# A change to a kernel

A Trainium2 kernel in raw Bass. Each change is traced through the code before it is run; then its result is given, and at the end why.

## The inputs

The reference program's inputs, by name, type and shape:

~~~text
x: float32 [2, 2048, 512]
ctx_2048: float32 [2, 128, 1024]
mask_S_fk1: float32 [2048]
mask_S_fk0: float32 [2048]
L0_xattn_Wq: float32 [512, 1024]
L0_xattn_Wk: float32 [1024, 1024]
L0_xattn_Wv: float32 [1024, 1024]
L0_xattn_Wo: float32 [1024, 512]
L0_xattn_bo: float32 [512]
L0_xattn_token_indices_A: int32 [2]
L0_xattn_token_indices_B: int32 [2]
L1_xattn_Wq: float32 [512, 1024]
L1_xattn_Wk: float32 [1024, 1024]
L1_xattn_Wv: float32 [1024, 1024]
L1_xattn_Wo: float32 [1024, 512]
L1_xattn_bo: float32 [512]
L1_xattn_token_indices_A: int32 [2]
L1_xattn_token_indices_B: int32 [2]
~~~

## The kernel

This version passes the check below.

~~~python
from contextlib import ExitStack
import concourse.bass as bass
from concourse import mybir
F32 = mybir.dt.float32
F32R = mybir.dt.float32r
I32 = mybir.dt.int32
ALU = mybir.AluOpType
ACT = mybir.ActivationFunctionType
AX_X = mybir.AxisListType.X
P = 128
LAYERS = 2
SUPPRESS = 20.0
def two_cross_attentions(nc, xT, ctxT, masks, Wk, Wv, Wq, Wo, bo, idx, yT):
    C, ROWS = xT.shape
    CT, BT = ctxT.shape
    HW = masks.shape[1]
    INNER = Wk.shape[2]
    B = ROWS // HW
    T = BT // B
    NI = idx.shape[1] // (2 * LAYERS)
    D = 64
    H = INNER // D
    PAIRS = H // 2
    Q = 512
    NCH = ROWS // Q
    CPB = HW // Q
    TOTAL = LAYERS * NCH
    XT = C // P
    KTL = CT // P
    NB = Q // P
    SCALE = float(D) ** -0.5
    SUP = 64
    MRW = 96
    AHEAD = 2
    NORM = 5
    assert T == P and PAIRS == 8 and XT == 4 and NB == 4 and NCH == 8 and B == 2
    km_d = nc.dram_tensor("km_d", (LAYERS * B, P, H * T), F32, kind="Internal").ap()
    kt_d = nc.dram_tensor("kt_d", (LAYERS * B, P, H * T), F32, kind="Internal").ap()
    v_d = nc.dram_tensor("v_d", (LAYERS * B, T, INNER), F32, kind="Internal").ap()
    sup_d = nc.dram_tensor("sup_d", (4, HW), F32, kind="Internal").ap()
    x1_d = nc.dram_tensor("x1_d", (C, ROWS), F32, kind="Internal").ap()
    with ExitStack() as ctx:
        def sb(name, shape, dt):
            return ctx.enter_context(nc.sbuf_tensor(name, shape, dt))
        def sem(name):
            return ctx.enter_context(nc.semaphore(name))
        wq_hi = sb("wq_hi", [P, PAIRS, XT, P], F32R)
        wq_lo = sb("wq_lo", [P, PAIRS, XT, P], F32R)
        wo_hi = sb("wo_hi", [P, 2, XT, 4, P], F32R)
        wo_lo = sb("wo_lo", [P, 2, XT, 4, P], F32R)
        km = sb("km", [P, H, T], F32R)
        kt = sb("kt", [P, H, T], F32R)
        v = sb("v", [P, INNER], F32)
        x_f = sb("x_f", [P, XT, Q], F32)
        x_hi = sb("x_hi", [P, XT, Q], F32R)
        x_lo = sb("x_lo", [P, XT, Q], F32R)
        qe = sb("qe", [P, 2, 2, Q], F32R)
        qt = sb("qt", [P, 2, 2, Q], F32R)
        probs = sb("probs", [P, 4, 2, Q], F32)
        o_f = sb("o_f", [P, 4, Q], F32)
        o_hi = sb("o_hi", [P, 8, Q], F32R)
        o_lo = sb("o_lo", [P, 8, Q], F32R)
        res = sb("res", [P, XT, Q], F32)
        w_st = sb("w_st", [P, 2, 4, P], F32)
        rec = sb("rec", [P, Q], F32)
        rec_hi = sb("rec_hi", [P, Q], F32R)
        rec_lo = sb("rec_lo", [P, Q], F32R)
        sup_c = sb("sup_c", [P, Q], F32R)
        mneg = sb("mneg", [P, 2, NB, 32], F32)
        ident = sb("ident", [P, P], F32)
        rsel = sb("rsel", [P, 4, P], F32R)
        ssel = sb("ssel", [P, 2, 32], F32)
        bo_s = sb("bo_s", [P, LAYERS, XT], F32)
        c_f = x_f[:, :, :].rearrange("p a (b n) -> p (a b) n", n=BT)
        c_hi = x_hi[:, :, :].rearrange("p a (b n) -> p (a b) n", n=BT)
        c_lo = x_lo[:, :, :].rearrange("p a (b n) -> p (a b) n", n=BT)
        stage = [res[:, 0:2, :], res[:, 2:4, :], o_f[:, 0:2, :], o_f[:, 2:4, :]]
        stage = [s.rearrange("p a b -> p (a b)") for s in stage]
        s_hi = [o_hi[:, 2 * i:2 * i + 2, :].rearrange("p a b -> p (a b)") for i in range(4)]
        s_lo = [o_lo[:, 2 * i:2 * i + 2, :].rearrange("p a b -> p (a b)") for i in range(4)]
        k_hi = qt[:, :, :, :].rearrange("p a b n -> p (a b n)")
        k_lo = qe[:, :, :, :].rearrange("p a b n -> p (a b n)")
        v_s = probs[:, 0:2, :, :].rearrange("p b n c -> p b (n c)")
        tok = rec
        ind = probs[:, 2, :, :].rearrange("p a n -> p (a n)")
        ind_a, ind_b, ind_n = (ind[:, i * T:(i + 1) * T] for i in range(3))
        idx_f = ind[:, 3 * T:3 * T + 2 * LAYERS * NI]
        idx_w = ind[:, 3 * T + 32:3 * T + 32 + 2 * LAYERS * NI]
        row_s = ind[:, 3 * T + 64:3 * T + 128]
        ints = probs[:, 3, 0, :].bitcast(I32)
        ext = sup_c[:, :].rearrange("p (l a t) -> p l a t", l=LAYERS, a=2)
        MR = 2 * HW // P
        m_f, m_hi, m_lo = w_st[0:MR, 0, 0, :], rec_hi[0:MR, 0:P], rec_lo[0:MR, 0:P]
        banks = [ctx.enter_context(nc.psum_tensor(f"bank{i}", [P, 512], F32)) for i in range(8)]
        q_ps, bc_ps, out_ps = banks[0], banks[2], banks[3]
        lg_ps = [banks[4], banks[5]]
        mx_ps = [banks[1], lg_ps[1]]
        pv_ps, sum_ps = banks[6], banks[7]
        c_in = sem("c_in")
        c_split = sem("c_split")
        w_in = [sem(f"w_in{i}") for i in range(4)]
        w_hi_done = sem("w_hi_done")
        w_lo_done = sem("w_lo_done")
        w_used = sem("w_used")
        k_hi_done = sem("k_hi_done")
        k_lo_done = sem("k_lo_done")
        k_out = sem("k_out")
        v_done = sem("v_done")
        v_out = sem("v_out")
        consts = sem("consts")
        pool_c = sem("pool_c")
        small_in = sem("small_in")
        sup_out = sem("sup_out")
        ext_out = sem("ext_out")
        x_in = sem("x_in")
        x_hi_done = sem("x_hi_done")
        x_lo_done = sem("x_lo_done")
        sup_in = sem("sup_in")
        km_in = [sem(f"km_in{i}") for i in range(2)]
        kt_in = [sem(f"kt_in{i}") for i in range(2)]
        v_in = [sem(f"v_in{i}") for i in range(2)]
        q_done = sem("q_done")
        qhi_done = sem("qhi_done")
        qlo_done = sem("qlo_done")
        qdup_done = sem("qdup_done")
        mz_done = sem("mz_done")
        mx_done = sem("mx_done")
        mred_done = sem("mred_done")
        mt_done = sem("mt_done")
        mrow_done = sem("mrow_done")
        lg_done = sem("lg_done")
        p_done = sem("p_done")
        pv_done = sem("pv_done")
        sum_done = sem("sum_done")
        oun_done = sem("oun_done")
        rec_raw = sem("rec_raw")
        rec_h = sem("rec_h")
        rec_done = sem("rec_done")
        bc_done = sem("bc_done")
        on_done = sem("on_done")
        oh_done = sem("oh_done")
        o_done = sem("o_done")
        out_done = sem("out_done")
        res_done = sem("res_done")
        r_in = [sem(f"r_in{i}") for i in range(XT)]
        y_out = [sem(f"y_out{i}") for i in range(XT)]
        sl_in = [sem("wq_sl_in"), sem("wo_sl_in")]
        sl_hi = [sem("wq_sl_hi"), sem("wo_sl_hi")]
        sl_lo = [sem("wq_sl_lo"), sem("wo_sl_lo")]
        block = ctx.enter_context(nc.Block())
        W_TILES = 2 * KTL
        KV = LAYERS * W_TILES
        K_STORES = 3 * 2 * B
        EXTRA = 8
        BIAS_STEPS = 4
        DVE_CONSTS = BIAS_STEPS + 5 + 8 + 24 + LAYERS * (2 * (1 + 2 * NI) + 2 + 4)
        POOL_CONSTS = 10
        def need(eng, s, count):
            if not isinstance(count, int) or count > 0:
                eng.wait_ge(s, count)
        def pair(g, s, off):
            i = s + off
            dg, i = i // PAIRS, i % PAIRS
            c = g + dg
            if isinstance(c, int) and not 0 <= c < TOTAL:
                return None
            return c * PAIRS + i, c, i
        def chunks(eng, step):
            for s in (6, 7):
                step(-1, s, 0)
            for layer in range(LAYERS):
                g0 = layer * NCH
                alone = range(2) if layer == 0 else range(g0, g0 + 1)
                for g in alone:
                    for s in range(PAIRS):
                        step(g, s, layer)
                with eng.Fori(alone[-1] + 1, g0 + NCH - 1) as g:
                    for s in range(PAIRS):
                        step(g, s, layer)
                for s in range(PAIRS):
                    step(g0 + NCH - 1, s, layer)
            for s in range(PAIRS):
                step(TOTAL, s, LAYERS - 1)
        def layer_of(g, layer):
            return g // NCH if isinstance(g, int) else layer
        @block.sync
        def _(sp):
            sp.dma_start(c_f, ctxT.rearrange("(k p) n -> p k n", p=P)).then_inc(c_in, 16)
            def w_load(w, l):
                need(sp, w_lo_done, l * W_TILES + w - 3)
                kk = w % KTL
                src = (Wk if w < KTL else Wv)[l, kk * P:(kk + 1) * P, :]
                sp.dma_start(stage[w % 4], src).then_inc(w_in[w % 4], 16)
            def layer_loads(l, first):
                for w in range(W_TILES):
                    w_load(w, l)
                    if w == 1 and first:
                        sp.dma_start(m_f, masks.rearrange("a (r n) -> (a r) n", n=P)).then_inc(small_in, 16)
                        sp.dma_start(ints[:, 0:2 * LAYERS * NI],
                                     idx.partition_broadcast(P)).then_inc(small_in, 16)
                        sp.dma_start(bo_s[:, :, :], bo.rearrange("p (l t) -> p l t", t=XT)).then_inc(small_in, 16)
                    if w == W_TILES - 4:
                        need(sp, k_hi_done, 4 * (l + 1))
                        need(sp, k_lo_done, 4 * (l + 1))
                        for part, dst, row in ((k_hi, km_d, 0), (k_lo, kt_d, 0), (k_hi, kt_d, D)):
                            src = part.bitcast(F32).rearrange("p (m b t) -> p m b t", m=PAIRS, b=B)
                            for b in range(B):
                                rows = dst[l * B + b, row:row + D, :].rearrange("d (m h t) -> d m h t", h=2, t=T)
                                for h in range(2):
                                    sp.dma_start(rows[:, :, h, :], src[h * D:(h + 1) * D, :, b, :]).then_inc(k_out, 16)
            layer_loads(0, True)
            layer_loads(1, False)
            for j in range(8):
                need(sp, w_lo_done, KV + j - 3)
                if j < 4:
                    src, dst = Wq[0, j * P:(j + 1) * P, :], stage[j % 4]
                else:
                    src = Wo[0, (j - 4) * 2 * P:(j - 3) * 2 * P, :].rearrange("(a p) n -> p a n", p=P)
                    dst = stage[j % 4].rearrange("p (a n) -> p a n", a=2)
                sp.dma_start(dst, src).then_inc(w_in[j % 4], 16)
            sp.wait_ge(consts, BIAS_STEPS)
            for i, part in enumerate((m_hi, m_lo)):
                for a in range(2):
                    sp.dma_start(sup_d[2 * a + i, :].rearrange("(r n) -> r n", n=P),
                                 part[a * MR // 2:(a + 1) * MR // 2, :].bitcast(F32)).then_inc(sup_out, 16)
            def index(value):
                return value if isinstance(value, int) else sp.snap(value)
            def load_x(c, layer):
                need(sp, x_lo_done, XT * c)
                src = xT if layer == 0 else x1_d
                if layer:
                    for t in range(XT):
                        sp.wait_ge(y_out[t], 16 * (c - NCH + 1))
                col = (c - layer * NCH) * Q
                sp.dma_start(x_f[:, :, :], src[:, bass.ds(col, Q)].rearrange("(t p) n -> p t n", p=P)).then_inc(x_in, 16)
            def load_sup(c):
                at = index(c % CPB)
                need(sp, mz_done, 2 * PAIRS * c)
                sp.dma_start(sup_c[SUP:SUP + 4, :].bitcast(F32), sup_d[:, bass.ds(at * Q, Q)]).then_inc(sup_in, 16)
            def load_k(c, half):
                lb = index(c // CPB)
                need(sp, lg_done, 2 * (PAIRS * (c - 1) + 4 * (half + 1)))
                hs = slice(half * 8 * T, (half + 1) * 8 * T)
                dst = km[:, half * 8:half * 8 + 8, :].rearrange("p h t -> p (h t)").bitcast(F32)
                if isinstance(c, int) and c == 0:
                    sp.dma_start(dst[SUP:P, :], km_d[lb, SUP:P, hs]).then_inc(km_in[half], 16)
                else:
                    sp.dma_start(dst[SUP:SUP + 4, :], km_d[lb, SUP:SUP + 4, hs]).then_inc(km_in[half], 16)
                sp.dma_start(dst[0:D, :], km_d[lb, 0:D, hs]).then_inc(km_in[half], 16)
                sp.dma_start(kt[:, half * 8:half * 8 + 8, :].rearrange("p h t -> p (h t)").bitcast(F32),
                             kt_d[lb, :, hs]).then_inc(kt_in[half], 16)
            def load_v(c, half):
                lb = index(c // CPB)
                need(sp, pv_done, PAIRS * (c - 1) + 4 * (half + 1))
                cs = slice(half * 512, (half + 1) * 512)
                sp.dma_start(v[:, cs], v_d[lb, :, cs]).then_inc(v_in[half], 16)
            def load_res(c, t, layer):
                need(sp, y_out[t], 16 * c)
                src = xT if layer == 0 else x1_d
                sp.dma_start(res[:, t, :], src[t * P:(t + 1) * P, bass.ds((c - layer * NCH + 1) * Q - Q, Q)]).then_inc(r_in[t], 16)
            sp.wait_ge(c_split, 4)
            load_x(0, 0)
            sp.wait_ge(k_out, 16 * K_STORES * LAYERS)
            sp.wait_ge(ext_out, 16 * LAYERS * B)
            load_k(0, 0)
            load_k(0, 1)
            sp.wait_ge(v_out, 16 * B * LAYERS)
            load_v(0, 0)
            load_v(0, 1)
            sp.wait_ge(sup_out, 16 * 4)
            sp.wait_ge(pool_c, POOL_CONSTS)
            load_sup(0)
            sp.wait_ge(w_lo_done, KV + EXTRA)
            def step(g, s, layer):
                inside = not isinstance(g, int)
                nxt = inside or g + 1 < TOTAL
                here = inside or 0 <= g < TOTAL
                before = inside or g >= 1
                if here and nxt:
                    if s == 0:
                        load_x(g + 1, layer_of(g + 1, layer))
                    if s == 5:
                        load_sup(g + 1)
                    if s == 4:
                        load_k(g + 1, 0)
                    if s == 5:
                        load_v(g + 1, 0)
                if here and before:
                    if s == 0:
                        load_k(g, 1)
                    if s == 1:
                        load_v(g, 1)
                if before and s == 0:
                    load_res(g - 1, XT - 1, layer_of(g - 1, layer))
                if here and s >= 5:
                    load_res(g, s - 5, layer_of(g, layer))
                if here and isinstance(g, int):
                    if g == NCH - 1:
                        need(sp, sl_lo[0], s)
                        sp.dma_start(w_st[:, 0, :, :], Wq[1, :, s * P:(s + 1) * P].rearrange("(k p) n -> p k n", p=P))\
                          .then_inc(sl_in[0], 16)
                    if g == NCH:
                        need(sp, sl_lo[1], s)
                        hf, t = s // 4, s % 4
                        src = Wo[1, hf * 4 * P:(hf + 1) * 4 * P, t * P:(t + 1) * P]
                        sp.dma_start(w_st[:, 1, :, :], src.rearrange("(k p) n -> p k n", p=P)).then_inc(sl_in[1], 16)
                if before and s >= 4:
                    t, c, lc = s - 4, g - 1, layer_of(g - 1, layer)
                    dst = yT if lc == LAYERS - 1 else x1_d
                    sp.wait_ge(res_done, PAIRS * c + s + 1)
                    sp.dma_start(dst[t * P:(t + 1) * P, bass.ds((c - lc * NCH + 1) * Q - Q, Q)], res[:, t, :]).then_inc(y_out[t], 16)
            chunks(sp, step)
            for t in range(XT):
                sp.wait_ge(y_out[t], 16 * TOTAL)
        @block.tensor
        def _(pe):
            pe.wait_ge(c_split, 4)
            for l in range(LAYERS):
                for w in range(W_TILES):
                    n, kk, sl = l * W_TILES + w, w % KTL, w % 4
                    pe.wait_ge(w_lo_done, n + 1)
                    parts = ((s_hi[sl], c_hi), (s_lo[sl], c_hi), (s_hi[sl], c_lo))
                    if w < KTL:
                        if w == 0 and l:
                            pe.wait_ge(k_lo_done, 4 * l)
                        for m in range(PAIRS):
                            for i, (wt, cx) in enumerate(parts):
                                mm = pe.matmul(banks[m // 2][:, (m % 2) * BT:(m % 2 + 1) * BT],
                                               wt[:, m * P:(m + 1) * P], cx[:, kk, :],
                                               start=(kk == 0 and i == 0 and m % 2 == 0),
                                               stop=(kk == KTL - 1 and i == 2), skip_group_check=True)
                    else:
                        if w == KTL and l:
                            pe.wait_ge(v_done, 4 * l)
                        for b in range(B):
                            for nh in range(2):
                                for i, (wt, cx) in enumerate(parts):
                                    mm = pe.matmul(banks[4 + 2 * b + nh][:, :], cx[:, kk, b * T:(b + 1) * T],
                                                   wt[:, nh * 512:(nh + 1) * 512],
                                                   start=(kk == 0 and i == 0), stop=(kk == KTL - 1 and i == 2))
                    mm.then_inc(w_used, 1)
            pe.wait_ge(k_lo_done, 4 * LAYERS)
            pe.wait_ge(v_done, 4 * LAYERS)
            pe.wait_ge(w_lo_done, KV + EXTRA)
            pe.wait_ge(consts, DVE_CONSTS)
            pe.wait_ge(pool_c, POOL_CONSTS)
            def logits(k, c, i):
                if i % 4 == 0:
                    pe.wait_ge(kt_in[i // 4], 16 * (c + 1))
                pe.wait_ge(qdup_done, k + 1)
                for h in range(2):
                    pe.wait_ge(qlo_done, 2 * k + h + 1)
                    pe.wait_ge(mrow_done, 2 * k + h + 1)
                    need(pe, p_done, 2 * k + h - 1)
                    hd = 2 * i + h
                    pe.matmul(lg_ps[h][:, :], km[:, hd, :], qe[:, i % 2, h, :], start=True, stop=False)
                    pe.matmul(lg_ps[h][:, :], kt[:, hd, :], qt[:, i % 2, h, :], start=False, stop=True)\
                      .then_inc(lg_done, 1)
            def spread(k, c, i):
                if i % 4 == 0:
                    pe.wait_ge(rec_done, 2 * c + i // 4 + 1)
                need(pe, on_done, k)
                pe.matmul(bc_ps[:, :], rsel[:, i % 4, :], rec_hi[:, :], start=True, stop=False)
                pe.matmul(bc_ps[:, :], rsel[:, i % 4, :], rec_lo[:, :], start=False, stop=True).then_inc(bc_done, 1)
            def maxima(k, c, i, h):
                if i % 4 == 0 and h == 0:
                    pe.wait_ge(km_in[i // 4], 32 * (c + 1))
                if h == 0:
                    pe.wait_ge(mz_done, 2 * k + 2)
                    need(pe, mrow_done, 2 * k)
                else:
                    need(pe, p_done, 2 * k)
                pe.wait_ge(qhi_done, 2 * k + h + 1)
                for n in range(NB):
                    mm = pe.matmul(mx_ps[h][:, n * T:(n + 1) * T], qe[:, i % 2, h, n * P:(n + 1) * P],
                                   km[:, 2 * i + h, :], start=True, stop=True)
                mm.then_inc(mx_done, 1)
            def turn_maxima(k, c, i):
                pe.wait_ge(mred_done, 2 * k + 2)
                for n in range(NB):
                    mm = pe.transpose(mx_ps[0][0:32, n * P:(n + 1) * P], mneg[:, i % 2, n, :], ident[:, :])
                mm.then_inc(mt_done, 1)
            def probs_v(k, c, i):
                if i % 4 == 0:
                    pe.wait_ge(v_in[i // 4], 16 * (c + 1))
                pe.wait_ge(p_done, 2 * k + 2)
                need(pe, oun_done, k)
                for h in range(2):
                    hd = 2 * i + h
                    mm = pe.matmul(pv_ps[h * D:(h + 1) * D, :], v[:, hd * D:(hd + 1) * D], probs[:, i % 4, h, :],
                                   start=True, stop=True)
                mm.then_inc(pv_done, 1)
            def denominators(k, c, i):
                rnd = (i // 2) % 2
                if rnd == 0:
                    need(pe, rec_raw, 2 * c + i // 4)
                for j in range(4):
                    mm = pe.matmul(sum_ps[32 * j:32 * j + 32, :], ssel[:, rnd, :], probs[:, (i - 1 + j // 2) % 4, j % 2, :],
                                   start=(rnd == 0), stop=(rnd == 1), skip_group_check=True)
                mm.then_inc(sum_done, 1)
            def project_q(k, c, i):
                if i == 0:
                    pe.wait_ge(x_hi_done, XT * (c + 1))
                if isinstance(c, int) and c == NCH:
                    pe.wait_ge(sl_lo[0], i + 1)
                need(pe, qhi_done, 2 * k)
                need(pe, qlo_done, 2 * k)
                n = 0
                for wt, xx in ((wq_hi, x_hi), (wq_lo, x_hi), (wq_hi, x_lo)):
                    if i == 0 and xx is x_lo:
                        pe.wait_ge(x_lo_done, XT * (c + 1))
                    for t in range(XT):
                        mm = pe.matmul(q_ps[:, :], wt[:, i, t, :], xx[:, t, :], start=(n == 0), stop=(n == 3 * XT - 1))
                        n += 1
                mm.then_inc(q_done, 1)
            def project_out(k, c, i, lc):
                hf, t = i // 4, i % 4
                if lc:
                    pe.wait_ge(sl_lo[1], i + 1)
                need(pe, res_done, k)
                for kk in range(4):
                    if t == 0:
                        pe.wait_ge(o_done, PAIRS * c + 4 * hf + kk + 1)
                    for n, (wt, oo) in enumerate(((wo_hi, o_hi), (wo_lo, o_hi), (wo_hi, o_lo))):
                        mm = pe.matmul(out_ps[:, :], wt[:, hf, t, kk, :], oo[:, 4 * hf + kk, :],
                                       start=(kk == 0 and n == 0), stop=(kk == 3 and n == 2))
                mm.then_inc(out_done, 1)
            def step(g, s, layer):
                now, ahead, far = pair(g, s, 0), pair(g, s, 1), pair(g, s, AHEAD)
                last, norm, unit = pair(g, s, -1), pair(g, s, -NORM), pair(g, s, -PAIRS)
                if now:
                    logits(*now)
                if last:
                    probs_v(*last)
                    if last[2] % 2:
                        denominators(*last)
                if ahead:
                    maxima(*ahead, 0)
                    maxima(*ahead, 1)
                if norm:
                    spread(*norm)
                if unit:
                    project_out(*unit, layer_of(unit[1], layer))
                if ahead:
                    turn_maxima(*ahead)
                if far:
                    project_q(*far)
            chunks(pe, step)
        @block.scalar
        def _(act):
            act.wait_ge(c_in, 16)
            nc.scalar.copy(c_hi[:, 0:4, :], c_f[:, 0:4, :]).then_inc(c_split, 1)
            nc.scalar.copy(c_hi[:, 4:8, :], c_f[:, 4:8, :]).then_inc(c_split, 1)
            for n in range(KV + EXTRA):
                l, w, sl = n // W_TILES, n % W_TILES, n % 4
                act.wait_ge(w_in[sl], 16 * (n // 4 + 1))
                if n < KV:
                    need(act, w_used, n - 3)
                    nc.scalar.copy(s_hi[sl], stage[sl]).then_inc(w_hi_done, 1)
                else:
                    j = n - KV
                    if j < 4:
                        dst = wq_hi[:, :, j, :]
                        src = stage[sl].rearrange("p (m c) -> p m c", c=P)
                    else:
                        dst = wo_hi[:, (j - 4) // 2, :, 2 * (j % 2):2 * (j % 2) + 2, :]
                        src = stage[sl].rearrange("p (a t c) -> p t a c", a=2, c=P)
                    nc.scalar.copy(dst, src).then_inc(w_hi_done, 1)
                if n < KV and w == KTL + 1:
                    act.wait_ge(w_used, l * W_TILES + KTL)
                    if l:
                        act.wait_ge(k_out, 16 * K_STORES * l)
                    for m in range(4):
                        nc.scalar.mul(k_hi[:, m * 512:(m + 1) * 512], banks[m][:, :], SCALE).then_inc(k_hi_done, 1)
                if n in (W_TILES + 1, KV + 1):
                    lv = n // W_TILES - 1
                    act.wait_ge(w_used, (lv + 1) * W_TILES)
                    if lv:
                        act.wait_ge(v_out, 16 * B * lv)
                    for m in range(4):
                        nc.scalar.copy(v_s[:, m // 2, (m % 2) * 512:(m % 2 + 1) * 512], banks[4 + m][:, :]).then_inc(v_done, 1)
                    act.wait_ge(v_done, 4 * (lv + 1))
                    for b in range(B):
                        act.dma_start(v_d[lv * B + b, :, :], v_s[:, b, :]).then_inc(v_out, 16)
            act.wait_ge(k_out, 16 * K_STORES * LAYERS)
            act.wait_ge(v_out, 16 * B * LAYERS)
            act.wait_ge(w_used, KV)
            act.wait_ge(w_lo_done, KV + EXTRA)
            def q_hi(k, c, i):
                act.wait_ge(q_done, k + 1)
                for h in range(2):
                    need(act, lg_done, 2 * k + h - 3)
                    nc.scalar.copy(qe[0:D, i % 2, h, :], q_ps[h * D:(h + 1) * D, :]).then_inc(qhi_done, 1)
            def exps(k, c, i):
                need(act, sum_done, PAIRS // 2 * c + i // 2 - 1)
                for h in range(2):
                    act.wait_ge(lg_done, 2 * k + h + 1)
                    nc.scalar.activation(probs[:, i % 4, h, :], lg_ps[h][:, :], ACT.Exp).then_inc(p_done, 1)
            def copy_o(k, c, i):
                act.wait_ge(pv_done, k + 1)
                need(act, o_done, k - 3)
                nc.scalar.copy(o_f[:, i % 4, :], pv_ps[:, :]).then_inc(oun_done, 1)
            def max_rows(k, c, i):
                act.wait_ge(mt_done, k + 1)
                for h in range(2):
                    nc.scalar.copy(qe[MRW:P, i % 2, h, :], mx_ps[0][0:32, :]).then_inc(mrow_done, 1)
            def split_x(c):
                act.wait_ge(x_in, 16 * (c + 1))
                need(act, q_done, PAIRS * c)
                for t in range(XT):
                    nc.scalar.copy(x_hi[:, t, :], x_f[:, t, :]).then_inc(x_hi_done, 1)
            def slice_hi(which, n, dst, s_used, used):
                act.wait_ge(sl_in[which], 16 * (n + 1))
                act.wait_ge(s_used, used)
                nc.scalar.copy(dst, w_st[:, which, :, :]).then_inc(sl_hi[which], 1)
            split_x(0)
            def step(g, s, layer):
                now, ahead, last = pair(g, s, 0), pair(g, s, 1), pair(g, s, -1)
                if ahead:
                    q_hi(*ahead)
                if now:
                    exps(*now)
                if s == 6 and (not isinstance(g, int) or 0 <= g < TOTAL - 1):
                    split_x(g + 1)
                if ahead:
                    max_rows(*ahead)
                if last:
                    copy_o(*last)
                if isinstance(g, int) and g == NCH - 1:
                    slice_hi(0, s, wq_hi[:, s, :, :], q_done, PAIRS * g + s + 1)
                if isinstance(g, int) and g == NCH:
                    for n in ([s - 1] if s else []) + ([s] if s == PAIRS - 1 else []):
                        slice_hi(1, n, wo_hi[:, n // 4, n % 4, :, :], out_done, PAIRS * (g - 1) + n + 1)
            chunks(act, step)
        @block.vector
        def _(dve):
            chain = [0]
            def link(ins):
                chain[0] += 1
                ins.then_inc(consts, 1)
                dve.wait_ge(consts, chain[0])
            dve.wait_ge(c_split, 2)
            for i in range(2):
                nc.vector.tensor_tensor(c_lo[:, 4 * i:4 * i + 4, :], c_f[:, 4 * i:4 * i + 4, :],
                                        c_hi[:, 4 * i:4 * i + 4, :], ALU.subtract).then_inc(c_split, 1)
            def bias_rows():
                dve.wait_ge(small_in, 16 * 3)
                rows = m_f
                link(nc.vector.tensor_scalar(rows, rows, -1.0, 1.0, ALU.mult, ALU.add))
                link(nc.vector.tensor_scalar(rows, rows, -SUPPRESS / 2, None, ALU.mult))
                link(nc.vector.tensor_copy(m_hi, rows))
                link(nc.vector.tensor_tensor(m_lo, rows, m_hi, ALU.subtract))
            def const_tables():
                dve.wait_ge(pool_c, 2)
                link(nc.vector.tensor_copy(idx_f, ints[:, 0:2 * LAYERS * NI]))
                link(nc.vector.tensor_copy(tok[:, 0:T], ints[:, 64:64 + T]))
                link(nc.vector.tensor_copy(row_s[:, 0:1], ints[:, 32:33]))
                link(nc.vector.tensor_scalar(idx_w, idx_f, float(T), None, ALU.add))
                link(nc.vector.tensor_scalar(ident[:, :], tok[:, 0:P], row_s[:, 0:1], None, ALU.is_equal))
                def is_row(dst, lo, hi):
                    link(nc.vector.tensor_scalar(dst, row_s[:, 0:1], float(lo), None, ALU.is_ge))
                    link(nc.vector.scalar_tensor_tensor(out=dst, in0=row_s[:, 0:1], scalar=float(hi), in1=dst,
                                                        op0=ALU.is_lt, op1=ALU.mult))
                for n, lo in enumerate((SUP, SUP + 2)):
                    is_row(row_s[:, 1 + n:2 + n], lo, lo + 2)
                for h in range(2):
                    is_row(row_s[:, 3 + h:4 + h], MRW + h, MRW + h + 1)
                for n in range(4):
                    for h in range(2):
                        r = 32 * (2 * (n % 2) + h) + n // 2
                        c0 = 5 + 2 * n + h
                        is_row(row_s[:, c0:c0 + 1], r, r + 1)
                        link(nc.vector.tensor_scalar(rsel[:, n, h * D:(h + 1) * D], tok[:, 0:D], 0.0,
                                                     row_s[:, c0:c0 + 1], ALU.mult, ALU.add))
                for l in range(LAYERS):
                    for a, dst in enumerate((ind_a, ind_b)):
                        link(nc.vector.memset(dst, 0.0))
                        for n in range(NI):
                            at = (2 * l + a) * NI + n
                            for col in (idx_f, idx_w):
                                link(nc.vector.scalar_tensor_tensor(out=dst, in0=tok[:, 0:T], scalar=col[:, at:at + 1],
                                                                    in1=dst, op0=ALU.is_equal, op1=ALU.max))
                    link(nc.vector.tensor_scalar(ind_n, ind_b, -1.0, 1.0, ALU.mult, ALU.add))
                    link(nc.vector.tensor_tensor(ind_a, ind_a, ind_n, ALU.mult))
                    for h in range(2):
                        link(nc.vector.tensor_scalar(ind_n, ind_a, row_s[:, 1:2], row_s[:, 3 + h:4 + h], ALU.mult, ALU.add))
                        link(nc.vector.scalar_tensor_tensor(out=ext[:, l, h, :], in0=ind_b, scalar=row_s[:, 2:3], in1=ind_n,
                                                            op0=ALU.mult, op1=ALU.add))
            for n in range(KV + EXTRA):
                l, w, sl = n // W_TILES, n % W_TILES, n % 4
                dve.wait_ge(w_hi_done, n + 1)
                if n < KV:
                    nc.vector.tensor_tensor(s_lo[sl], stage[sl], s_hi[sl], ALU.subtract).then_inc(w_lo_done, 1)
                else:
                    j = n - KV
                    if j < 4:
                        dst, hi = wq_lo[:, :, j, :], wq_hi[:, :, j, :]
                        src = stage[sl].rearrange("p (m c) -> p m c", c=P)
                        nc.vector.tensor_tensor(dst, src, hi, ALU.subtract).then_inc(w_lo_done, 1)
                    else:
                        a0 = 2 * (j % 2)
                        dst = wo_lo[:, (j - 4) // 2, :, a0:a0 + 2, :]
                        hi = wo_hi[:, (j - 4) // 2, :, a0:a0 + 2, :]
                        src = stage[sl].rearrange("p (a t c) -> p t a c", a=2, c=P)
                        nc.vector.tensor_tensor(dst, src, hi, ALU.subtract).then_inc(w_lo_done, 1)
                if n == 3:
                    bias_rows()
                if n == 5:
                    const_tables()
                if n < KV and w == KTL + 1:
                    for m in range(4):
                        dve.wait_ge(k_hi_done, 4 * l + m + 1)
                        nc.vector.scalar_tensor_tensor(out=k_lo[:, m * 512:(m + 1) * 512], in0=banks[m][:, :], scalar=SCALE,
                                                       in1=k_hi[:, m * 512:(m + 1) * 512], op0=ALU.mult,
                                                       op1=ALU.subtract).then_inc(k_lo_done, 1)
            assert chain[0] == DVE_CONSTS, chain[0]
            dve.wait_ge(k_out, 16 * K_STORES * LAYERS)
            def q_lo(k, c, i):
                for h in range(2):
                    dve.wait_ge(qhi_done, 2 * k + h + 1)
                    need(dve, lg_done, 2 * k + h - 3)
                    nc.vector.tensor_tensor(qt[D:P, i % 2, h, :], q_ps[h * D:(h + 1) * D, :], qe[0:D, i % 2, h, :],
                                            ALU.subtract).then_inc(qlo_done, 1)
            def q_dup(k, c, i):
                nc.vector.tensor_copy(qt[0:D, i % 2, :, :], qe[0:D, i % 2, :, :]).then_inc(qdup_done, 1)
            def row_max(k, c, i, h):
                dve.wait_ge(mx_done, 2 * k + h + 1)
                if h == 0:
                    need(dve, mt_done, k - 1)
                nc.vector.tensor_reduce(mneg[:, i % 2, :, h], mx_ps[h][:, :].rearrange("p (n t) -> p n t", t=T), AX_X,
                                        ALU.max, negate=True).then_inc(mred_done, 1)
            def normalise(k, c, i):
                dve.wait_ge(bc_done, k + 1)
                dve.wait_ge(oun_done, k + 1)
                nc.vector.tensor_tensor(o_f[:, i % 4, :], o_f[:, i % 4, :], bc_ps[:, :], ALU.mult).then_inc(on_done, 1)
            def split_o(k, c, i):
                need(dve, out_done, PAIRS * c + 4 * (i // 4) - 4)
                dve.wait_ge(on_done, k + 1)
                nc.vector.tensor_copy(o_hi[:, i, :], o_f[:, i % 4, :]).then_inc(oh_done, 1)
                dve.wait_ge(oh_done, k + 1)
                nc.vector.tensor_tensor(o_lo[:, i, :], o_f[:, i % 4, :], o_hi[:, i, :], ALU.subtract).then_inc(o_done, 1)
            def reciprocals(k, c, i):
                n = 2 * c + i // 4
                dve.wait_ge(sum_done, 2 * n + 2)
                nc.vector.reciprocal(rec[:, :], sum_ps[:, :]).then_inc(rec_raw, 1)
                need(dve, bc_done, 4 * n)
                dve.wait_ge(rec_raw, n + 1)
                nc.vector.tensor_copy(rec_hi[:, :], rec[:, :]).then_inc(rec_h, 1)
                dve.wait_ge(rec_h, n + 1)
                nc.vector.tensor_tensor(rec_lo[:, :], rec[:, :], rec_hi[:, :], ALU.subtract).then_inc(rec_done, 1)
            def add_out(k, c, i, lc):
                hf, t = i // 4, i % 4
                dve.wait_ge(out_done, k + 1)
                if hf == 0:
                    dve.wait_ge(r_in[t], 16 * (c + 1))
                    ins = nc.vector.scalar_tensor_tensor(out=res[:, t, :], in0=out_ps[:, :], scalar=bo_s[:, lc, t:t + 1],
                                                         in1=res[:, t, :], op0=ALU.add, op1=ALU.add)
                else:
                    dve.wait_ge(res_done, k - 3)
                    ins = nc.vector.tensor_tensor(res[:, t, :], out_ps[:, :], res[:, t, :], ALU.add)
                ins.then_inc(res_done, 1)
            def split_x(c):
                for t in range(XT):
                    dve.wait_ge(x_hi_done, XT * c + t + 1)
                    nc.vector.tensor_tensor(x_lo[:, t, :], x_f[:, t, :], x_hi[:, t, :], ALU.subtract).then_inc(x_lo_done, 1)
            def slice_lo(which, n, dst, hi):
                dve.wait_ge(sl_hi[which], n + 1)
                nc.vector.tensor_tensor(dst, w_st[:, which, :, :], hi, ALU.subtract).then_inc(sl_lo[which], 1)
            split_x(0)
            def step(g, s, layer):
                ahead, last, norm, unit = pair(g, s, 1), pair(g, s, -1), pair(g, s, -NORM), pair(g, s, -PAIRS)
                if ahead:
                    q_lo(*ahead)
                    q_dup(*ahead)
                    row_max(*ahead, 0)
                    row_max(*ahead, 1)
                if s == 6 and (not isinstance(g, int) or 0 <= g < TOTAL - 1):
                    split_x(g + 1)
                if norm:
                    normalise(*norm)
                    split_o(*norm)
                if unit:
                    add_out(*unit, layer_of(unit[1], layer))
                if last and last[2] % 4 == 3:
                    reciprocals(*last)
                if isinstance(g, int) and g == NCH - 1:
                    slice_lo(0, s, wq_lo[:, s, :, :], wq_hi[:, s, :, :])
                if isinstance(g, int) and g == NCH:
                    for n in ([s - 1] if s else []) + ([s] if s == PAIRS - 1 else []):
                        slice_lo(1, n, wo_lo[:, n // 4, n % 4, :, :], wo_hi[:, n // 4, n % 4, :, :])
            chunks(dve, step)
        @block.gpsimd
        def _(pool):
            nc.gpsimd.iota(ints[:, 64:64 + T], pattern=[[1, T]], base=0, channel_multiplier=0).then_inc(pool_c, 1)
            nc.gpsimd.iota(ints[:, 32:33], pattern=[[0, 1]], base=0, channel_multiplier=1).then_inc(pool_c, 1)
            nc.gpsimd.memset(mneg[:, :, :, :], 0.0).then_inc(pool_c, 1)
            for r in range(2):
                nc.gpsimd.memset(ssel[:, r, 0:1], 1.0 - r).then_inc(pool_c, 1)
                nc.gpsimd.memset(ssel[:, r, 1:2], float(r)).then_inc(pool_c, 1)
                nc.gpsimd.memset(ssel[:, r, 2:32], 1.0 - r).then_inc(pool_c, 1)
            pool.wait_ge(consts, DVE_CONSTS)
            for l in range(LAYERS):
                for b in range(B):
                    rows = km_d[l * B + b, SUP:P, :].rearrange("p (m n) -> p m n", m=PAIRS)
                    src = ext[SUP:P, l, :, :].bitcast(F32).rearrange("p a t -> p (a t)").unsqueeze(1).to_broadcast([P - SUP, PAIRS, 2 * T])
                    pool.dma_start(rows, src).then_inc(ext_out, 16)
            pool.wait_ge(ext_out, 16 * LAYERS * B)
            pool.wait_ge(pool_c, POOL_CONSTS - 1)
            nc.gpsimd.memset(sup_c[SUP:P, :].bitcast(F32), 0.0).then_inc(pool_c, 1)
            pool.wait_ge(pool_c, POOL_CONSTS)
            pool.wait_ge(k_out, 16 * K_STORES * LAYERS)
            def rows(k, c, i):
                need(pool, lg_done, 2 * k - 2)
                if i == 0:
                    pool.wait_ge(sup_in, 16 * (c + 1))
                for h in range(2):
                    src = sup_c[SUP:P, :].bitcast(F32)
                    nc.gpsimd.tensor_tensor(qe[SUP:P, i % 2, h, :], src, src, ALU.add).then_inc(mz_done, 1)
            def step(g, s, layer):
                far = pair(g, s, AHEAD)
                if far:
                    rows(*far)
            chunks(pool, step)
def kernel(**inputs):
    import numpy as np
    import concourse.bacc as bacc
    from concourse.bass_utils import run_bass_kernel_spmd
    a = {k: np.asarray(x) for k, x in inputs.items()}
    Bn, HWn, Cn = a["x"].shape
    lay = ("L0_xattn_", "L1_xattn_")
    arrays = {
        "xT": np.ascontiguousarray(a["x"].reshape(Bn * HWn, Cn).T),
        "ctxT": np.ascontiguousarray(a["ctx_2048"].reshape(-1, a["ctx_2048"].shape[-1]).T),
        "masks": np.stack([a["mask_S_fk1"], a["mask_S_fk0"]]),
        "Wk": np.stack([a[l + "Wk"] for l in lay]),
        "Wv": np.stack([a[l + "Wv"] for l in lay]),
        "Wq": np.stack([a[l + "Wq"] for l in lay]),
        "Wo": np.stack([a[l + "Wo"] for l in lay]),
        "bo": np.ascontiguousarray(np.stack([a[l + "bo"] for l in lay]).reshape(-1, P).T),
        "idx": np.concatenate([a[l + "token_indices_" + s] for l in lay for s in "AB"])[None, :],
    }
    nc = bacc.Bacc("TRN2", target_bir_lowering=False, num_devices=1)
    args = [nc.dram_tensor(n, x.shape, mybir.dt.from_np(x.dtype), kind="ExternalInput").ap() for n, x in arrays.items()]
    yT = nc.dram_tensor("yT", (Cn, Bn * HWn), F32, kind="ExternalOutput").ap()
    two_cross_attentions(nc, *args, yT)
    r = run_bass_kernel_spmd(nc, [arrays], core_ids=[0])
    return np.ascontiguousarray(r.results[0]["yT"].T).reshape(Bn, HWn, Cn)
~~~

## The check

Each version is built for the chip and then run in the instruction-level simulator with its race detector on. The run must end, and the outputs must be finite and agree with the reference within bounds. A version can fail by a data race, a semaphore race, a deadlock, NaN or inf, wrong values, a read of memory that it has not written, or a refusal by the build. The simulator fills memory that was never written with NaN and refuses most reads of bytes that still belong to an earlier tile.

## Change 1, to the kernel above

~~~diff
--- before.py
+++ after.py
@@ -296,14 +296,16 @@
                     load_res(g, s - 5, layer_of(g, layer))
                 if here and isinstance(g, int):
                     if g == NCH - 1:
-                        need(sp, sl_lo[0], s)
-                        sp.dma_start(w_st[:, 0, :, :], Wq[1, :, s * P:(s + 1) * P].rearrange("(k p) n -> p k n", p=P))\
+                        need(sp, sl_lo[0], s - 1)
+                        sp.dma_start(w_st[:, s % 2, :, :], Wq[1, :, s * P:(s + 1) * P].rearrange("(k p) n -> p k n", p=P))\
                           .then_inc(sl_in[0], 16)
                     if g == NCH:
-                        need(sp, sl_lo[1], s)
+                        if s == 0:
+                            sp.wait_ge(sl_lo[0], PAIRS)
+                        need(sp, sl_lo[1], s - 1)
                         hf, t = s // 4, s % 4
                         src = Wo[1, hf * 4 * P:(hf + 1) * 4 * P, t * P:(t + 1) * P]
-                        sp.dma_start(w_st[:, 1, :, :], src.rearrange("(k p) n -> p k n", p=P)).then_inc(sl_in[1], 16)
+                        sp.dma_start(w_st[:, s % 2, :, :], src.rearrange("(k p) n -> p k n", p=P)).then_inc(sl_in[1], 16)
                 if before and s >= 4:
                     t, c, lc = s - 4, g - 1, layer_of(g - 1, layer)
                     dst = yT if lc == LAYERS - 1 else x1_d
@@ -413,18 +415,20 @@
                         mm = pe.matmul(q_ps[:, :], wt[:, i, t, :], xx[:, t, :], start=(n == 0), stop=(n == 3 * XT - 1))
                         n += 1
                 mm.then_inc(q_done, 1)
-            def project_out(k, c, i, lc):
+            def project_out(k, c, i, tiles, lc):
                 hf, t = i // 4, i % 4
-                if lc:
-                    pe.wait_ge(sl_lo[1], i + 1)
-                need(pe, res_done, k)
-                for kk in range(4):
+                if tiles[0] == 0:
+                    if lc:
+                        pe.wait_ge(sl_lo[1], i + 1)
+                    need(pe, res_done, k)
+                for kk in tiles:
                     if t == 0:
                         pe.wait_ge(o_done, PAIRS * c + 4 * hf + kk + 1)
                     for n, (wt, oo) in enumerate(((wo_hi, o_hi), (wo_lo, o_hi), (wo_hi, o_lo))):
                         mm = pe.matmul(out_ps[:, :], wt[:, hf, t, kk, :], oo[:, 4 * hf + kk, :],
                                        start=(kk == 0 and n == 0), stop=(kk == 3 and n == 2))
-                mm.then_inc(out_done, 1)
+                if tiles[-1] == 3:
+                    mm.then_inc(out_done, 1)
             def step(g, s, layer):
                 now, ahead, far = pair(g, s, 0), pair(g, s, 1), pair(g, s, AHEAD)
                 last, norm, unit = pair(g, s, -1), pair(g, s, -NORM), pair(g, s, -PAIRS)
@@ -436,13 +440,16 @@
                         denominators(*last)
                 if ahead:
                     maxima(*ahead, 0)
-                    maxima(*ahead, 1)
                 if norm:
                     spread(*norm)
+                if ahead:
+                    maxima(*ahead, 1)
                 if unit:
-                    project_out(*unit, layer_of(unit[1], layer))
+                    project_out(*unit, range(3), layer_of(unit[1], layer))
                 if ahead:
                     turn_maxima(*ahead)
+                if unit:
+                    project_out(*unit, range(3, 4), layer_of(unit[1], layer))
                 if far:
                     project_q(*far)
             chunks(pe, step)
@@ -496,6 +503,9 @@
                 for h in range(2):
                     act.wait_ge(lg_done, 2 * k + h + 1)
                     nc.scalar.activation(probs[:, i % 4, h, :], lg_ps[h][:, :], ACT.Exp).then_inc(p_done, 1)
+            def q_dup(k, c, i):
+                act.wait_ge(qhi_done, 2 * k + 2)
+                nc.scalar.copy(qt[0:D, i % 2, :, :], qe[0:D, i % 2, :, :]).then_inc(qdup_done, 1)
             def copy_o(k, c, i):
                 act.wait_ge(pv_done, k + 1)
                 need(act, o_done, k - 3)
@@ -509,10 +519,10 @@
                 need(act, q_done, PAIRS * c)
                 for t in range(XT):
                     nc.scalar.copy(x_hi[:, t, :], x_f[:, t, :]).then_inc(x_hi_done, 1)
-            def slice_hi(which, n, dst, s_used, used):
+            def slice_hi(which, n, slot, dst, s_used, used):
                 act.wait_ge(sl_in[which], 16 * (n + 1))
                 act.wait_ge(s_used, used)
-                nc.scalar.copy(dst, w_st[:, which, :, :]).then_inc(sl_hi[which], 1)
+                nc.scalar.copy(dst, w_st[:, slot, :, :]).then_inc(sl_hi[which], 1)
             split_x(0)
             def step(g, s, layer):
                 now, ahead, last = pair(g, s, 0), pair(g, s, 1), pair(g, s, -1)
@@ -520,6 +530,8 @@
                     q_hi(*ahead)
                 if now:
                     exps(*now)
+                if ahead:
+                    q_dup(*ahead)
                 if s == 6 and (not isinstance(g, int) or 0 <= g < TOTAL - 1):
                     split_x(g + 1)
                 if ahead:
@@ -527,10 +539,10 @@
                 if last:
                     copy_o(*last)
                 if isinstance(g, int) and g == NCH - 1:
-                    slice_hi(0, s, wq_hi[:, s, :, :], q_done, PAIRS * g + s + 1)
+                    slice_hi(0, s, s % 2, wq_hi[:, s, :, :], q_done, PAIRS * g + s + 1)
                 if isinstance(g, int) and g == NCH:
                     for n in ([s - 1] if s else []) + ([s] if s == PAIRS - 1 else []):
-                        slice_hi(1, n, wo_hi[:, n // 4, n % 4, :, :], out_done, PAIRS * (g - 1) + n + 1)
+                        slice_hi(1, n, n % 2, wo_hi[:, n // 4, n % 4, :, :], out_done, PAIRS * (g - 1) + n + 1)
             chunks(act, step)
         @block.vector
         def _(dve):
@@ -621,8 +633,6 @@
                     need(dve, lg_done, 2 * k + h - 3)
                     nc.vector.tensor_tensor(qt[D:P, i % 2, h, :], q_ps[h * D:(h + 1) * D, :], qe[0:D, i % 2, h, :],
                                             ALU.subtract).then_inc(qlo_done, 1)
-            def q_dup(k, c, i):
-                nc.vector.tensor_copy(qt[0:D, i % 2, :, :], qe[0:D, i % 2, :, :]).then_inc(qdup_done, 1)
             def row_max(k, c, i, h):
                 dve.wait_ge(mx_done, 2 * k + h + 1)
                 if h == 0:
@@ -663,15 +673,14 @@
                 for t in range(XT):
                     dve.wait_ge(x_hi_done, XT * c + t + 1)
                     nc.vector.tensor_tensor(x_lo[:, t, :], x_f[:, t, :], x_hi[:, t, :], ALU.subtract).then_inc(x_lo_done, 1)
-            def slice_lo(which, n, dst, hi):
+            def slice_lo(which, n, slot, dst, hi):
                 dve.wait_ge(sl_hi[which], n + 1)
-                nc.vector.tensor_tensor(dst, w_st[:, which, :, :], hi, ALU.subtract).then_inc(sl_lo[which], 1)
+                nc.vector.tensor_tensor(dst, w_st[:, slot, :, :], hi, ALU.subtract).then_inc(sl_lo[which], 1)
             split_x(0)
             def step(g, s, layer):
                 ahead, last, norm, unit = pair(g, s, 1), pair(g, s, -1), pair(g, s, -NORM), pair(g, s, -PAIRS)
                 if ahead:
                     q_lo(*ahead)
-                    q_dup(*ahead)
                     row_max(*ahead, 0)
                     row_max(*ahead, 1)
                 if s == 6 and (not isinstance(g, int) or 0 <= g < TOTAL - 1):
@@ -679,15 +688,15 @@
                 if norm:
                     normalise(*norm)
                     split_o(*norm)
+                if last and last[2] % 4 == 3:
+                    reciprocals(*last)
                 if unit:
                     add_out(*unit, layer_of(unit[1], layer))
-                if last and last[2] % 4 == 3:
-                    reciprocals(*last)
                 if isinstance(g, int) and g == NCH - 1:
-                    slice_lo(0, s, wq_lo[:, s, :, :], wq_hi[:, s, :, :])
+                    slice_lo(0, s, s % 2, wq_lo[:, s, :, :], wq_hi[:, s, :, :])
                 if isinstance(g, int) and g == NCH:
                     for n in ([s - 1] if s else []) + ([s] if s == PAIRS - 1 else []):
-                        slice_lo(1, n, wo_lo[:, n // 4, n % 4, :, :], wo_hi[:, n // 4, n % 4, :, :])
+                        slice_lo(1, n, n % 2, wo_lo[:, n // 4, n % 4, :, :], wo_hi[:, n // 4, n % 4, :, :])
             chunks(dve, step)
         @block.gpsimd
         def _(pool):
~~~

### Trace

1. Hunks, in order.
 - SP: `w_st` slice DMAs go to slot `s % 2` instead of slot 0 (Wq) or 1 (Wo); the waits become `s - 1`; a wait on `sl_lo[0]` at `g == NCH, s == 0` is added. Touches `w_st`, `sl_in[0..1]`, `sl_lo[0..1]`.
 - PE `project_out`: takes `tiles`; waits sit under `tiles[0] == 0`, the increment under `tiles[-1] == 3`. Touches bank 3, `out_done`.
 - PE `step`: `spread` goes between the two `maxima`; `turn_maxima` goes between kk 0..2 and kk 3. Banks 1, 2, 3, 5.
 - ACT: `q_dup` is new, after `exps`. Touches `qt[0:D]`, `qdup_done`.
 - ACT and DVE: `slice_hi` and `slice_lo` take a slot.
 - DVE: `q_dup` is removed; `reciprocals` goes before `add_out`.

2. Slot reuse in `w_st`: can a DMA overwrite a slot still being read? Wq slice s needs `sl_lo[0] >= s - 1`, so slices 0..s-2 are through DVE. s=2 needs 1, so slice 0 has left slot 0; s=7 needs 6, so slice 5 has left slot 1. `slice_lo(n)` follows `slice_hi(n)` through `sl_hi`, so the ACT read is over too. At g=8, s=0, `sp.wait_ge(sl_lo[0], PAIRS)` frees both slots before the first Wo load. Slot 0 was `m_f` early on, but SP passes `w_lo_done` at KV + EXTRA, behind `bias_rows` in the DVE stream with its linked waits. The bytes are protected against overwrite.

3. The same loads, from the side of their completion count: how many can be in flight on one semaphore? Before the change, slice s waited for `sl_lo[0] >= s`, so slice s-1 had been waited for by ACT and consumed. Now at g=7:
 - s=0: `need(..., -1)` emits nothing; slice 0 is issued, `.then_inc(sl_in[0], 16)`.
 - s=1: `need(..., 0)` emits nothing; slice 1 is issued with the same semaphore.
 - ACT then runs `act.wait_ge(sl_in[which], 16 * (n + 1))`, which is 16 for n=0.
 
 Does another SP wait between the two issues supply the order? The only one at s=1 is in `load_v(7, 1)`: `pv_done >= 8*6 + 4*2 = 56`. PE raises that in `probs_v` for k=55, which waits on `p_done >= 112`, given by ACT's `exps` at g=6, s=7. ACT's `slice_hi(0, 0)` comes at the end of g=7, s=0, after `copy_o(55)`, which itself waits for that same `pv_done` 56. So 56 says nothing about slice 0 having landed or about ACT's wait having passed. Nothing closes this.

4. Can the count of 16 be met by mixed increments? The Trainium skill, on DMA, says a DMA's sixteen increments come from engines that finish independently, that completion is not FIFO per issuing engine, and that two in-flight DMAs sharing one semaphore let a wait pass early; it asks for one semaphore per in-flight slot. Both slices have 128 outer partitions, so they can spread over 16 engines. Engine 0 may post for slice 0 and slice 1 while engine 15 has posted for neither; 16 is then reachable with part of slice 0 missing. ACT would copy a stale `w_st` slot 0 into `wq_hi`.

5. Middle and last trips. s=3 waits for `sl_lo[0] >= 2`, so slices 0 and 1 are settled, but slice 2 may be in flight beside slice 3 while ACT waits for 48. At s=7, `sl_lo[0] >= 6` alone leaves slices 6 and 7 together; `load_res(7, 2)` there waits on `y_out`, an older store. At g=8 the same holds for `sl_in[1]`: slices 0 and 1 are issued with no `sl_lo[1]` wait, and ACT takes slice 0 only at s=1. The two slots have one semaphore per weight, where other overlapping streams of this code use arrays (`w_in`, `r_in`, `km_in`). This is a finding: a semaphore race.

6. Is `project_out` still one accumulation? range(3) emits kk 0,1,2 with `start` only at kk=0; range(3, 4) emits kk=3 with `stop` and the single `out_done`. Between them `turn_maxima` writes bank 1, not bank 3, so the written-bits of bank 3 stay. The `o_done` wait for kk=3 is inside the loop and is kept. `res_done` is waited on before the first tile. Closed.

7. Can the new PE order deadlock? `spread` for i waits on `on_done >= k`, raised by DVE one step earlier. For i=0 (s=5) it waits on `rec_done`, from `reciprocals` at s=4, which needs `sum_done` from PE's early `denominators` at s=4. DVE at step s needs `mx_done` for both heads before `normalise`; PE emits `maxima 0`, `spread`, `maxima 1` without needing the current `normalise`. `turn_maxima` needs only `row_max`. kk=3 at s=0 needs `o_done` from `split_o` for i=3 in that step, after `row_max` and `spread`, both already issued. At s=4 kk=3 needs i=7, likewise. No cycle.

8. `reciprocals` before `add_out`: for last i=3 at s=4, `bc_done >= 8c` is given by the `spread` of chunk c-1, i=7, earlier in that PE step. For i=7 at s=0, n=2c+1 needs 8c+4, the `spread` of i=3 in that same step. `out_done` is not needed. Closed.

9. `q_dup` on ACT: is `qt[0:D]` free and is `qe` written? `q_hi` for h=1 waits for `lg_done >= 2k - 2`, covering both logits of pair k-2, the last users of that parity. `act.wait_ge(qhi_done, 2 * k + 2)` covers ACT's own writes to `qe`. The staging use of `qt` as `k_hi` ends at `k_out`, which ACT waits for before its steps. DVE writes `qt[D:P]`, other partitions. First trip is g=-1, s=7, k=0: `logits(0)` waits for `qdup_done` 1, issued one step before. SBUF to SBUF float32r on ACT is the kind of access `q_hi` and `split_x` already make, and the start partition is 0. Closed.

10. Slot arguments of `slice_hi` and `slice_lo` match the DMAs: Wq uses s % 2 with n=s; Wo uses n % 2 with n=s-1, and n=7 in addition at s=7. For Wo s=2 the wait is `sl_lo[1] >= 1`, supplied by DVE at s=1. No deadlock.

11. Weighing: the order changes, the split accumulation and `q_dup` close. What remains is two slice loads in flight on one `sl_in` semaphore while ACT waits for a partial total. It is present in the ordering on every schedule, whatever the timing, although stale bytes would only follow on some. The missing wait is on the semaphore itself, so a race on `sl_in[0]` at g=7 is the first failure expected; stale weights and an unordered DMA write against the ACT read are its consequence.

Verdict before the run: it fails with a semaphore race (chance of passing: 6 in 100).

### Result

The version failed with a semaphore race.

~~~text
SemaphoreRace: Activation (I-6122) waits for semaphore $160 wq_sl_in >= 16, which can be met by SP (I-379) (incremented it to 16) and also by SP (I-382) (incremented it to 32): on hardware the wait may pass after either.
~~~

## Trying a fix

Steps 3 to 5 found this fault: the wait of Activation (I-6122) for `wq_sl_in` >= 16 can be met by SP (I-379) or SP (I-382), the loads of slices 0 and 1. Each `w_st` slot needs its own completion semaphore, for Wo as well.

~~~diff
--- before.py
+++ after.py
@@ -145,5 +145,5 @@
         r_in = [sem(f"r_in{i}") for i in range(XT)]
         y_out = [sem(f"y_out{i}") for i in range(XT)]
-        sl_in = [sem("wq_sl_in"), sem("wo_sl_in")]
+        sl_in = [[sem(f"{w}_sl_in{i}") for i in range(2)] for w in ("wq", "wo")]
         sl_hi = [sem("wq_sl_hi"), sem("wo_sl_hi")]
         sl_lo = [sem("wq_sl_lo"), sem("wo_sl_lo")]
@@ -299,5 +299,5 @@
                         need(sp, sl_lo[0], s - 1)
                         sp.dma_start(w_st[:, s % 2, :, :], Wq[1, :, s * P:(s + 1) * P].rearrange("(k p) n -> p k n", p=P))\
-                          .then_inc(sl_in[0], 16)
+                          .then_inc(sl_in[0][s % 2], 16)
                     if g == NCH:
                         if s == 0:
@@ -306,5 +306,5 @@
                         hf, t = s // 4, s % 4
                         src = Wo[1, hf * 4 * P:(hf + 1) * 4 * P, t * P:(t + 1) * P]
-                        sp.dma_start(w_st[:, s % 2, :, :], src.rearrange("(k p) n -> p k n", p=P)).then_inc(sl_in[1], 16)
+                        sp.dma_start(w_st[:, s % 2, :, :], src.rearrange("(k p) n -> p k n", p=P)).then_inc(sl_in[1][s % 2], 16)
                 if before and s >= 4:
                     t, c, lc = s - 4, g - 1, layer_of(g - 1, layer)
@@ -521,5 +521,5 @@
                     nc.scalar.copy(x_hi[:, t, :], x_f[:, t, :]).then_inc(x_hi_done, 1)
             def slice_hi(which, n, slot, dst, s_used, used):
-                act.wait_ge(sl_in[which], 16 * (n + 1))
+                act.wait_ge(sl_in[which][slot], 16 * (n // 2 + 1))
                 act.wait_ge(s_used, used)
                 nc.scalar.copy(dst, w_st[:, slot, :, :]).then_inc(sl_hi[which], 1)
~~~

Slice n is the (n // 2 + 1)-th load on its slot's semaphore, so the counts run 16, 32, 48, 64. The next load there waits for `sl_lo` of slice n, which follows the ACT wait through `sl_hi`; its increments are therefore ordered after that wait. The risk is a wrong count or a second fault hidden by the first, in the new `q_dup` or the PE order. Two more semaphores are a small cost, and the other waits trace clean. Chance of passing: 90 in 100.

The patched version passed the check.

The patched version passes, so the run confirms separate semaphores with these counts in the simulator; it was not run on a chip. The patch cures the fault: SP may still issue two slices ahead, and nothing of the change is given up. The Wo half of the patch was not tested alone, since the failing run stopped at the Wq semaphore.

## Why change 1 failed

The rule comes from the message and from the Trainium skill: two DMAs in flight on one semaphore may fill each other's count, since sixteen engines finish independently. Before the change, `need(sp, sl_lo[0], s)` held slice s back until `slice_lo` had consumed slice s-1, hence until after ACT's wait. A chip would be exposed too: ACT could copy a partly landed slot into `wq_hi` (not run).

The trace in hindsight. The deciding steps are 3 and 4, carried on in 5 to `sl_in[1]`, which the patched version also splits; the message names only `wq_sl_in`.

Step 5 is loose in one clause: "`load_res(7, 2)` there waits on `y_out`, an older store". Its `need(sp, y_out[t], 16 * c)` with c = 7 asks for 112, which is the store of chunk 6, issued at g = 7, s = 6: one step earlier in that same trip and after slice 6's DMA. It is older than slice 7 but not than slice 6. The reported race, of slices 0 and 1, is unaffected.

Step 9 is false in one clause: "SBUF to SBUF float32r on ACT is the kind of access `q_hi` and `split_x` already make". `q_hi` reads `q_ps`, which is PSUM, and `split_x` reads the float32 `x_f`; both only write float32r, while `q_dup` also reads it from `qe`. The patched version has the same `q_dup`, so the verdict is unaffected.

The patched version's pass settles, for the simulator, the doubts closed in steps 6 to 10: the split accumulation, the moved `spread` and `reciprocals`, and `q_dup` on ACT.

To carry over. When a change lets a second DMA be issued earlier on a semaphore where a consumer waits for an intermediate total, check that its increments are ordered after that wait or after the increments that the wait counted. If they are ordered after neither, use separate semaphores, such as one per buffer slot, or add a wait that gives the order.
